# A change to a kernel

A Trainium2 kernel in raw Bass. Each change is traced through the code before it is run; then its result is given, and at the end why.

## The inputs

The reference program's inputs, by name, type and shape:

~~~text
L0_attn_inputs: float32 [8, 512, 256]
L0_attn_W_qkv: float32 [256, 4096]
L0_attn_W_out: float32 [2048, 256]
L0_ffn_alpha: float32 []
L0_ffn_w_gate: float32 [256, 8]
L0_ffn_b_gate: float32 [8]
L0_ffn_W1m: float32 [256, 1024]
L0_ffn_b1m: float32 [1024]
L0_ffn_W2m: float32 [1024, 256]
L0_ffn_b2m: float32 [256]
L0_ffn_W1e: float32 [8, 256, 1024]
L0_ffn_b1e: float32 [8, 1024]
L0_ffn_W2e: float32 [8, 1024, 256]
L0_ffn_b2e: float32 [8, 256]
L1_attn_W_write: float32 [256, 256]
L1_attn_W_read: float32 [256, 256]
L1_attn_decay: float32 [4]
L1_attn_log_alpha: float32 [4]
L1_ffn_g1: float32 [256]
L1_ffn_g2: float32 [256]
L1_ffn_wq: float32 [256, 256]
L1_ffn_wk: float32 [256, 64]
L1_ffn_wv: float32 [256, 64]
L1_ffn_wo: float32 [256, 256]
L1_ffn_gate: float32 [256, 4]
L1_ffn_w1: float32 [4, 256, 768]
L1_ffn_w2: float32 [4, 768, 256]
L1_ffn_w3: float32 [4, 256, 768]
~~~

## The kernel

This version passes the check below. Parts that the changes do not touch are left out, as marked.

~~~python
import numpy as np
import concourse.bass as bass
from concourse import mybir
from contextlib import ExitStack
F32 = mybir.dt.float32
F32R = mybir.dt.float32r
ALU = mybir.AluOpType
ACT = mybir.ActivationFunctionType
AX = mybir.AxisListType
SEQ = 512
D = 256
NP = 16
class Line:
    def __init__(self, counts):
        self.ops = []
        self.passed = {}
        self.counts = counts
        self.last = None
    def wait(self, *tokens):
        for tok in tokens:
            if tok is None:
                continue
            sem, val = tok
            if self.passed.get(sem.name, 0) < val:
                self.passed[sem.name] = val
                self.ops.append(lambda e, s=sem, v=val: e.wait_ge(s, v))
    def do(self, fn, sem=None, wait=(), by=1):
        self.wait(*wait)
        if sem is None:
            self.ops.append(fn)
            return None
        self.counts[sem.name] = self.counts.get(sem.name, 0) + by
        self.ops.append(lambda e: fn(e).then_inc(sem, by))
        self.last = (sem, self.counts[sem.name])
        return self.last
# ... lines 36 to 49 stand in the diff
        Ol_w = sb("Wol", [128, NP, D], F32R)
        Xh = sb("Xh", [128, 2, 2, SEQ], F32R)
# ... lines 52 to 62 left out
        X = sb("X", [128, 4, D])
# ... lines 64 to 71 left out
        HF = sb("HF", [128, 4])
        XM = sb("XM", [128, 2, 8])
        WG = sb("WG", [128, 2, 8])
        GT = sb("GT", [8, 7, 8])
        GI = sb("GI", [8, 8], mybir.dt.uint32)
# ... lines 77 to 82 stand in the diff
        s_out = sem("out")
        s_const = sem("const")
        s_wh, s_wl = sem("wh"), sem("wl")
        s_bn, s_rs, s_xn = sem("bn"), sem("rs"), sem("xn")
        s_xt, s_xhi, s_xlo = sem("xt"), sem("xhi"), sem("xlo")
# ... lines 88 to 91 left out
        s_s, s_ttr, s_exp, s_rc, s_nrm = sem("s"), sem("ttr"), sem("exp"), sem("rc"), sem("nrm")
        s_t, s_pta, s_ptv = sem("t"), sem("pta"), sem("ptv")
        s_pv, s_oh, s_ol = sem("pv"), sem("oh"), sem("ol")
# ... lines 95 to 101 stand in the diff
        def load_x(b):
            T["x", b] = SP.do(lambda e: e.dma_start(
                X[:, :, :], x_d[b * SEQ:(b + 1) * SEQ, :].rearrange("(t p) d -> p t d", p=128)),
                s_x[b % 2], [T.get(("xt", b - 1, 1))], by=16)
        load_x(0)
        T["id"] = SP.do(lambda e: e.dma_start(ID[:, :], id_d), s_in[1], by=16)
# ... lines 108 to 136 left out
        def split_w_lo(n):
# ... lines 138 to 140 left out
            T["wl", ch] = DVE.do(lambda e: e.tensor_tensor(lo, stage[sl], hi.bitcast(F32), ALU.subtract),
                                 s_wl, [T["w", n], T["wh", ch]])
            nxt = [m for m in range(n + 1, len(chunks)) if w_slot(m) == sl]
# ... lines 144 to 150 left out
        def norm_stats(b):
# ... lines 152 to 159 left out
            T["rs", b] = PO.do(lambda e: e.tensor_tensor(RS[:, :], RS[:, :], HF[:, :], ALU.pow), s_rs,
                               [r, T["half"]])
        def norm_apply(b):
            for i in range(4):
                T["xn", b, i] = DVE.do(lambda e, i=i: e.tensor_scalar(
                    X[:, i, :], X[:, i, :], MV[:, i, 0:1], RS[:, i:i + 1], ALU.subtract, ALU.mult), s_xn,
                    [T["rs", b]])
# ... lines 167 to 201 left out
        def three(out, stat, mov, kts, sem_, waits, first=True, last=True):
# ... lines 203 to 254 left out
        def k_two(g, h):
# ... lines 256 to 259 left out
            PO.wait(T["k2", g + h])
# ... lines 261 to 274 left out
        UNITS = [[(0, 3, 0)], [(0, 2, 0), (0, 0, 384)], [(0, 1, 0), (1, 1, 256)], [(1, 3, 0)], [(1, 2, 0), (1, 0, 384)]]
        TUNITS = [[(0, 0)], [(0, 1), (0, 3)], [(0, 2), (1, 2)], [(1, 0)], [(1, 1), (1, 3)]]
# ... lines 277 to 373 left out
                T["pt", n] = DVE.do(lambda e: e.tensor_copy(dst, bank[:, :]), s_ptv, waits)
# ... lines 375 to 426 left out
        def gate_logits():
            waits = [T["wg"]] + [T["xm", i, kt] for i in range(NB) for kt in range(2)] + proj_free()
            for kt in range(2):
                T["gl"] = PE.do(lambda e, kt=kt: e.matmul(pX[0:NB, 0:8], XM[:, kt, 0:NB], WG[:, kt, :],
                                                          start=kt == 0, stop=kt == 1), s_g, waits)
# ... lines 432 to 449 left out
            cl = dv(lambda e: e.tensor_scalar(A[:, 1:2], A[:, 0:1], 0.1, 1.0, ALU.max, ALU.min), T["al"])
# ... lines 451 to 490 left out
        for g in range(NG + 3):
            b, p = divmod(g, NP)
            for u in range(5):
# ... lines 494 to 553 left out
                if u == 2:
                    if 0 <= g - 2 < NG:
                        pv(g - 2, 0)
                    if g % 2 == 1 and 0 <= g + 1 < NG:
                        k_proj(g + 1)
                        late += [lambda g=g: (k_hi(g + 1, 0), k_hi(g + 1, 1), k_lo(g + 1, 0), k_lo(g + 1, 1),
                                             k_two(g + 1, 0), k_two(g + 1, 1))]
                if u == 3 and 0 <= g - 2 < NG:
# ... lines 562 to 600 stand in the diff
        XR = sb("XR", [128, 2, 4, D])
        SR = sb("SR", [128, 2, 4, D])
        TH = sb("TH", [128, 4, D])
        XN = sb("XN", [128, 4, D])
        BN = sb("BN", [128, 4, 6])
        MV = sb("MV", [128, 4, 2])
# ... lines 607 to 618 stand in the diff
        s_b1 = [sem(f"b1{i}") for i in range(5)]
        s_b2 = [sem(f"b2{i}") for i in range(5)]
        s_cw, s_al, s_ix, s_xn = sem("cw"), sem("al"), sem("ix"), sem("xn")
        s_xr = [sem("xr0"), sem("xr1")]
        s_sr = [sem("sr0"), sem("sr1")]
        s_o1 = [sem("o10"), sem("o11")]
        s_o2, s_th, s_x1, s_bn, s_rs, s_sq, s_r2, s_hf, s_o3 = (sem(n) for n in (
# ... lines 626 to 638 stand in the diff
        def expert(e, b, k):
            if (b, k) not in picked:
                picked[b, k] = e.value_load(IX[0:1, 8 * b + k:8 * b + k + 1], min_val=0, max_val=7)
            return picked[b, k]
        picked = {}
        def load_w1(w):
            b, k = order[w]
            free = [T.get(("stage1",)), T["ix"]]
            for c in range(4) if k == 0 else ():
                cols = slice(256 * c, 256 * c + 256)
                T["w", w, c] = SP.do(lambda e, cols=cols: e.dma_start(
                    S1[:, :, cols], w1m_d[:, cols].rearrange("(t p) n -> p t n", p=128)), s_w0[c], by=16)
                if c == 0:
                    load_x(0)
# ... lines 653 to 660 stand in the diff
                S1[:, :, :], w1e_d[bass.ds(expert(e, b, k - 1), 1), :, :].rearrange(
                    "a (t p) n -> p (a t) n", p=128)), s_w[0], free, by=16)
            for c in range(4):
                T["w", w, c] = t
            T["b1", w] = SP.do(lambda e: e.dma_start(
                B1[:, sl, :], b1e_d[bass.ds(expert(e, b, k - 1), 1), :, :].rearrange("a p n -> p (a n)")),
# ... lines 667 to 670 left out
        def load_w2(w, c=0):
            b, k = order[w]
            if k == 0:
                T["w", w, 4 + c] = SP.do(lambda e: e.dma_start(
                    S2[:, 2 * c:2 * c + 2, :], w2m_d[256 * c:256 * c + 256, :].rearrange("(t p) n -> p t n", p=128)),
                    s_w0[4 + c], by=16)
                return
            t = SP.do(lambda e: e.dma_start(
                S2[:, :, :], w2e_d[bass.ds(expert(e, b, k - 1), 1), :, :].rearrange(
                    "a (t p) n -> p (a t) n", p=128)), s_w[1], [T.get(("stage2",)), T["ix"]], by=16)
            for c in range(4):
                T["w", w, 4 + c] = t
# ... lines 683 to 687 left out
        def split(w, c):
# ... lines 689 to 696 left out
                T["wl", w, c] = DVE.do(lambda e: e.tensor_tensor(l, st, h.bitcast(F32), ALU.subtract), s_wl,
                                       [T["wh", w, c], last1])
# ... lines 699 to 706 left out
                T["wl", w, c] = DVE.do(lambda e: e.scalar_tensor_tensor(
                    out=l, in0=st, scalar=f, in1=h.bitcast(F32), op0=ALU.mult, op1=ALU.subtract), s_wl,
                    [T["wh", w, c], last2])
# ... lines 710 to 713 left out
        def mm1(n):
            w, j = divmod(n, 8)
            b, k = order[w]
            v = w if k else 0
            (h, l) = bufs(w)[0]
            js = slice(128 * j, 128 * j + 128)
            waits = [T["x", b], T["wh", v, j // 2], T["wl", v, j // 2], T.get(("ge", n - 3))]
            q = 0
            for kt in range(2):
                for a, m in ((h, Xh), (h, Xl), (l, Xh)):
                    tok = PE.do(lambda e, a=a, m=m, kt=kt, q=q: e.matmul(
                        pH[n % 3][:, :], a[:, kt, js], m[:, b % 2, kt, :], start=q == 0, stop=q == 5),
                        s_m1 if q == 5 else None, waits)
                    waits = ()
                    q += 1
            T["m1", n] = tok
        def gelu(n):
            w, j = divmod(n, 8)
            b, k = order[w]
            bi = B1[:, 4 if k == 0 else 2 * (b % 2) + k - 1, j:j + 1]
            T["ge", n] = AC.do(lambda e: e.activation(H[:, n % 3, :], pH[n % 3][:, :], ACT.Gelu_apprx_tanh, bias=bi),
                               s_ge, [T["m1", n], T["b1", w if k else 0], T.get(("hl", n - 3)), T.get(("hh", n - 3))])
        def hsplit(n):
            T["hh", n] = PO.do(lambda e: e.tensor_scalar(HH[:, n % 3, :], H[:, n % 3, :], 1.0, 1.0,
                                                         ALU.mult, ALU.mult), s_hh,
                               [T["ge", n], T.get(("m2", n - 3))])
            T["hl", n] = DVE.do(lambda e: e.tensor_tensor(HL[:, n % 3, :], H[:, n % 3, :],
                                                          HH[:, n % 3, :].bitcast(F32), ALU.subtract), s_hl,
                                [T["hh", n], T.get(("m2", n - 3))])
        def mm2(n):
            w, j = divmod(n, 8)
            b, k = order[w]
            v = w if k else 0
            (h, l) = bufs(w)[1]
            waits = [T["hh", n], T["hl", n], T["wh", v, 4 + j // 2], T["wl", v, 4 + j // 2]]
            if n % 24 == 0:
                waits.append(T.get(("yo", b - 2)))
            for i in range(4):
                ts = slice(128 * i, 128 * i + 128)
                out = pY[b % 2][i // 2][:, 256 * (i % 2):256 * (i % 2) + 256]
                for q, (a, m) in enumerate(((HH, h), (HH, l), (HL, h))):
                    st = n % 24 == 0 and i % 2 == 0 and q == 0
                    sp = n % 24 == 23 and q == 2
                    tok = PE.do(lambda e, a=a, m=m, out=out, ts=ts, st=st, sp=sp: e.matmul(
                        out, a[:, n % 3, ts], m[:, j, :], start=st, stop=sp, skip_group_check=True),
                        s_m2 if i == 3 and q == 2 else None, waits)
                    waits = ()
            T["m2", n] = tok
        def bias2(b):
            B = BB[:, b % 2, :]
            e1, e2 = 2 * (b % 2), 2 * (b % 2) + 1
            t = DVE.do(lambda e: e.scalar_tensor_tensor(out=B, in0=B2[:, e1, :], scalar=CW[:, b, 0:1],
                                                        in1=B2[:, 4, :], op0=ALU.mult, op1=ALU.add), s_bb,
                       [T["b2", 3 * b + 1], T["cw"], T["b2m"], T.get(("yo", b - 2))])
            T["bb", b] = DVE.do(lambda e: e.scalar_tensor_tensor(out=B, in0=B2[:, e2, :], scalar=CW[:, b, 1:2],
                                                                 in1=B, op0=ALU.mult, op1=ALU.add), s_bb,
                                [T["b2", 3 * b + 2], t])
        ALL = slice(0, 4)
        def y_evac(b, part=ALL):
# ... lines 773 to 777 left out
        def load_res(b):
            T["xr", b] = SP.do(lambda e: e.dma_start(
                XR[:, b % 2, :, :], x_d[b * SEQ:(b + 1) * SEQ, :].rearrange("(t p) d -> p t d", p=128)),
                s_xr[b % 2], [T.get(("x1", b - 2))], by=16)
            T["sr", b] = SP.do(lambda e: e.dma_start(
                SR[:, b % 2, :, :], s0_d[b * SEQ:(b + 1) * SEQ, :].rearrange("(t p) d -> p t d", p=128)),
                s_sr[b % 2], [T.get(("x1", b - 2))], by=16)
        def y_tanh(b, part=ALL):
# ... lines 786 to 788 left out
        def residual(b, step, part=ALL):
            Y, p = YO[:, b % 2, part, :], part.start
            if step == 0:
                T["u", b] = T["u", b, p] = DVE.do(lambda e: e.scalar_tensor_tensor(
                    out=Y, in0=TH[:, part, :], scalar=1.0, in1=Y, op0=ALU.add, op1=ALU.mult), s_x1, [T["th", b, p]])
            elif step == 1:
                T["v", b, p] = DVE.do(lambda e: e.scalar_tensor_tensor(
                    out=Y, in0=Y, scalar=0.5, in1=SR[:, b % 2, part, :], op0=ALU.mult, op1=ALU.mult), s_x1,
                    [T["u", b, p], T["sr", b]])
            else:
                T["x1", b] = T["x1", b, p] = DVE.do(lambda e: e.tensor_tensor(Y, Y, XR[:, b % 2, part, :], ALU.add),
                                                    s_x1, [T["v", b, p], T["xr", b]])
                T["y", b] = SP.do(lambda e: e.dma_start(rows(x1_d, b, part), Y), s_o1[b % 2], [T["x1", b]], by=16)
        def rows(x, b, part):
            return x[b * SEQ + 128 * part.start:b * SEQ + 128 * part.stop, :].rearrange("(t p) d -> p t d", p=128)
        def norm_stats(b, part=ALL):
# ... lines 805 to 814 left out
            T["rs", p] = PO.do(lambda e: e.tensor_tensor(RS[:, part], RS[:, part], HF[:, part], ALU.pow), s_rs,
                               [r, T["hf"]])
        def norm_apply(b, part=ALL):
            p = part.start
            for i in range(4)[part]:
                T["xn", b] = T["xn", b, p] = DVE.do(lambda e, i=i: e.tensor_scalar(
                    XN[:, i, :], YO[:, b % 2, i, :], MV[:, i, 0:1], RS[:, i:i + 1], ALU.subtract, ALU.mult), s_xn,
                    [T["rs", p], T.get(("o2", b - 1)), T.get(("sq", b - 1))])
            T["o2", b] = SP.do(lambda e: e.dma_start(rows(xn_d, b, part), XN[:, part, :]), s_o2, [T["xn", b]], by=16)
        def squares(b, part=ALL):
            p = part.start
            for i in range(4)[part]:
                T["sq", b] = T["sq", b, p] = AC.do(lambda e, i=i: e.activation(
                    TH[:, i, :], XN[:, i, :], ACT.Square, accum_out=SS[:, i:i + 1]), s_sq,
                    [T["xn", b, p], T["u", b, p], T.get(("r2a", b - 1))])
        def rms(b):
            T["r2a", b] = PO.do(lambda e: e.tensor_scalar(R2[:, b, :], SS[:, :], 1.0 / D, 1.1920928955078125e-07,
                                                          ALU.mult, ALU.add), s_r2, [T["sq", b]])
            T["r2", b] = PO.do(lambda e: e.tensor_tensor(R2[:, b, :], R2[:, b, :], HF[:, :], ALU.pow), s_r2,
# ... lines 834 to 901 stand in the diff
    tiles = [n * SEQ * 2 // 128 + 3 for _, n in GROUPS]
    return per[gr], 4 * sum(per[:gr]), tiles[gr], sum(tiles[:gr])
ROUTED = sum(4 * place(g)[0] for g in range(len(GROUPS)))
TILES = sum(place(g)[2] for g in range(len(GROUPS)))
PLAN = dict(
# ... lines 907 to 917 left out
    wo=[(90, (0,)), (91, (1,))],
    gate=[(102, ())], route=[(108, ())])
# ... lines 920 to 922 left out
D_LOAD = -20
SB, SC = tuple(range(10)), tuple(range(10))
# ... lines 925 to 940 stand in the diff
        PT = sb("PT", [128, NPT, SEQ])
        QA = sb("QA", [128, 4, 16, 64], F32R)
# ... lines 943 to 971 left out
        T1 = sb("T1", [128, 20, 16])
        T2 = sb("T2", [128, 20, 16])
        RO = sb("RO", [128, 20, 16])
        COS = sb("COS", [128, 4, 16])
# ... lines 976 to 983 left out
        R2 = sb("R2", [128, 4])
        HF = sb("HF", [128, 4])
# ... lines 986 to 1004 left out
        TR = sb("TR", [128, 4, 4])
        SM = sb("SM", [128, 3, 4])
        CB = sb("CB", [128, 4, 4])
# ... lines 1008 to 1013 stand in the diff
        s_xt, s_xh, s_xl = sem("xt"), sem("xh"), sem("xl")
        s_qkv, s_t12, s_ro, s_hi, s_lo, s_v = (sem(n) for n in ("qkv", "t12", "ro", "hi", "lo", "v"))
        s_a3, s_qt, s_kt = sem("a3"), sem("qt"), sem("kt")
        s_s, s_mx, s_m4, s_m4l, s_mt, s_ms, s_mr = (sem(n) for n in ("s", "mx", "m4", "m4l", "mt", "ms", "mr"))
        s_st, s_ex, s_mk, s_pv, s_os = (sem(n) for n in ("st", "ex", "mk", "pv", "os"))
# ... lines 1019 to 1031 stand in the diff
            return slice(b * SEQ, (b + 1) * SEQ)
        def load_tok(dst, src, b, sem_, *w):
            return SP.do(lambda e: e.dma_start(dst, src[rows(b), :].rearrange("(t p) d -> p t d", p=128)), sem_, w,
                         by=16)
        T["xa", 0] = load_tok(XA[:, :, :], xn_d, 0, s_xa)
        T["id"] = ld(0, ID[:, :], id_d)
# ... lines 1038 to 1060 left out
        s_w2 = sem("w2")
        T["msk"] = DVE.do(lambda e: e.tensor_copy(MSK[:, :], PT[:, 7, :]), s_w2, [tm])
        T["mkt"] = DVE.do(lambda e: e.tensor_copy(MKT[:, :], PT[:, 8, 0:128]), s_w2, [tn])
        T["idb"] = DVE.do(lambda e: e.tensor_copy(IDB[:, :], ID[:, :]), s_w2, [T["id"]])
        def pool(fn, sem_=s_c, *w):
            return PO.do(fn, sem_, w)
# ... lines 1067 to 1075 left out
        def split(hi, lo, st, scale, *w):
            a = PO.do(lambda e: e.tensor_scalar(hi, st, scale, 1.0, ALU.mult, ALU.mult), s_w, w)
            c = DVE.do(lambda e: e.scalar_tensor_tensor(out=lo, in0=st, scalar=scale, in1=hi.bitcast(F32),
                                                        op0=ALU.mult, op1=ALU.subtract), s_w2, (a,) + w)
            return [a, c]
# ... lines 1081 to 1117 left out
                T["xl", b, kt] = DVE.do(lambda e: e.tensor_tensor(lo, pX[m][:, :], hi.bitcast(F32), ALU.subtract),
                                        s_xl, [T["xh", b, kt], T["z1"]] + old)
# ... lines 1120 to 1212 left out
        UNITS = group(3, 2, 1, 0)
        TUNITS = group(0, 1, 2, 3)
# ... lines 1215 to 1359 left out
                T["x2", b, half] = DVE.do(lambda e: e.tensor_tensor(x, pX[m][:, :], x, ALU.add), s_x2,
                                          [tok, T["xe", b]])
# ... lines 1362 to 1403 left out
                    (lambda e: e.tensor_tensor(C2[:, :, :, :], C2[:, :, :, :], tri, ALU.mult), [T["tri"]]),
# ... lines 1405 to 1407 left out
                    (lambda e: e.tensor_scalar(MK[:, :, :], RK[:, :, :], 2.0, None, ALU.is_lt), [G(("pos", b - 1))],
                     lambda t: T.__setitem__(("mk", b), t)),
# ... lines 1410 to 1462 left out
                        (lambda e: e.tensor_copy(EI[:, :], OFF[0:1, :]), [G("zd")], lambda t: zeros(gr, t)),
# ... lines 1464 to 1508 left out
        def d_scores(b, p, u):
            n = (b * 2 + p) * 5 + u
            m = bank()
            wait = xtoks(b) + free[m]
            for q, (h, k, c) in enumerate(LUNITS[u]):
# ... lines 1514 to 1517 left out
                tok = three(pX[m][:, c:c + w], lambda kt: (XTh[r, p, s], XTl[r, p, s]),
                            lambda kt: (XTh[r, p, t], XTl[r, p, t]), (0,),
                            s_ds, wait, start=q == 0)
                wait = [tok] if u == 2 else ()
# ... lines 1522 to 1563 left out
                T["s1", b, half] = DVE.do(lambda e: e.tensor_tensor(x, pX[m][:, :], x, ALU.add), s_s1,
                                          [tok, T["xd", b]])
# ... lines 1566 to 1572 left out
        fns = dict(a1=a1, a2=a2, a3=a3, d_v=d_v, ds=d_scores, reads=d_reads, mt=m_trans, e1=e1, e2=e2, wo=e_wo,
                   gate=e_gate, route=e_route)
# ... lines 1575 to 1579 left out
        for slot, _, fn, a in sorted(want):
# ... lines 1581 to 1596 left out
        for s in range(first, max(slots) + 2):
            todo, waiting = waiting, []
# ... lines 1599 to 1602 left out
            for step in ORDER:
# ... lines 1604 to 1611 left out
                if step == "H":
                    for f in todo:
                        nxt = f()
                        if nxt:
                            waiting.append(nxt)
                if step == "V":
                    if 0 <= gc < 4 * NB:
# ... lines 1619 to 1621 left out
                        if 3 in ks:
                            waiting.append(lambda gc=gc: c_out(gc))
                    for fn, a in more.get(s, []):
                        fn(*a)
                        if fn is d_av and a[2][-1] == 3:
                            waiting.append(lambda a=a: (d_hi(a[0], a[1]), lambda: d_lo(a[0], a[1]))[1])
                if step == "M" and s in slots:
                    fn, a = slots[s]
                    waiting.append(fns[fn](*a))
# ... lines 1631 to 1651 stand in the diff
        W2l = sb("W2l", [128, 4, 6, D], F32R)
        NSG, NXS, NYS = 4, 3, 2
        SG = sb("SG", [128, NSG, 2, D])
# ... lines 1655 to 1657 left out
        S = sb("S", [128, 2, 768])
# ... lines 1659 to 1665 left out
        S1 = sb("S1", [128, 2, 2, D])
# ... lines 1667 to 1675 left out
        IX = sb("IX", [128, 32, 2], mybir.dt.uint32)
        WG = sb("WG", [128, 32, 2])
        PK = sb("PK", [1, 2, 5])
        PKI = sb("PKI", [1, 2, 5], mybir.dt.uint32)
        RWI = sb("RWI", [1, 2, 64], mybir.dt.uint32)
# ... lines 1681 to 1702 stand in the diff
        t_tt = ld(1, TT[:, :], tt_d[:, 0:64])
        t_pw = ld(2, PW[:, :], tt_d[:, 64:76])
        T["g2"] = ld(3, G2[:, :], g2_d)
        T["id"] = ld(4, ID[:, :], tt_d[:, 76:204])
        PER = 9
# ... lines 1708 to 1722 left out
        def load_w(n):
# ... lines 1724 to 1727 left out
            last = n - NSG if n >= PER + NSG else n - PER
            T["w", n] = PO.do(lambda e: e.dma_start(dst, src), s_sg[PER + (n - PER) % NSG],
                              [T["wl", last]], by=16)
        def split_w(n):
            kind = chunks[n][0]
            h, l, _ = parts(*chunks[n])
# ... lines 1734 to 1742 left out
                    T["wl", n] = DVE.do(lambda e, f=f, st=st, hk=hk, lk=lk: e.scalar_tensor_tensor(
                        out=lk, in0=st, scalar=f, in1=hk.bitcast(F32), op0=ALU.mult, op1=ALU.subtract), s_wl, w + [a])
# ... lines 1745 to 1748 left out
                    T["wl", n] = PO.do(lambda e, st=st, hk=hk, lk=lk: e.tensor_tensor(
                        lk, st, hk.bitcast(F32), ALU.subtract), s_wp, [PO.last])
# ... lines 1751 to 1755 left out
        def run(n):
            for fn, w, to in steps[:n]:
                T["step"] = DVE.do(fn, s_t, (G("step"),) + w)
                for key in to:
                    T[key] = T["step"]
            del steps[:n]
# ... lines 1762 to 1804 left out
                dv(lambda e: e.tensor_copy(c, r), T["row"])
# ... lines 1806 to 1813 left out
            dv(lambda e: e.tensor_copy(IX[:, :, :], ROW[:, :, :]), to=["ix"])
# ... lines 1815 to 1817 left out
        def load_x(t):
            g, i = tile(t)
            def go(e):
                v = e.value_load(RWI[0:1, g, i:i + 1], min_val=0, max_val=ROUTED - 128)
                return e.dma_start(XS[:, t % NXS, :], xs_d[bass.ds(v, 128), :])
            T["xs", t] = SP.do(go, s_xs[t % NXS], [G(("xt", t - NXS)), T["rwi", g]], by=16)
# ... lines 1824 to 1839 left out
            T["xl", t] = DVE.do(lambda e: e.tensor_tensor(l, src, h.bitcast(F32), ALU.subtract), s_xl,
                                [T["xh", t], G(("m1", t - 2, 2))])
        def bank(t, c):
            return pM[(3 * t + c) % NM]
        def weights(t, n):
            PE.wait(T["wl", n - 1])
            PE.ops.append(lambda e: e.wait_ge(s_wp, now[t] * (2 * PER) + 2 * n))
        def mm1(t):
            g, i = tile(t)
            if t:
                PE.wait(T["pki", g])
# ... lines 1851 to 1853 left out
            waits = [T["xh", t], T["xl", t]]
            if t == place(0)[2]:
                waits.append(T["wl", len(chunks) - 1])
            for c in range(3):
# ... lines 1858 to 1860 left out
                waits += [G(("rd", last)), G(("rd2", last))]
                q = 0
                for kt in range(2):
                    for x, w in ((Xh, WAh), (Xl, WAh), (Xh, WAl)):
                        tok = PE.do(lambda e, x=x, w=w, kt=kt, q=q, c=c: e.matmul(
                            bank(t, c)[:, :], x[:, t % 2, kt, :],
                            w[:, bass.ds(now[t], 1), kt, 512 * c:512 * c + 512].rearrange("p a b -> p (a b)"),
                            start=q == 0, stop=q == 5), s_m1 if q == 5 else None, waits)
# ... lines 1869 to 1901 left out
                T["hl", t, c] = DVE.do(lambda e, h=h, l=l, src=src: e.tensor_tensor(
                    l, src, h.bitcast(F32), ALU.subtract), s_hl, [T["hh", t, c], G(("m2", t - 2))])
        def mm2(t):
            if t == 0:
                weights(t, PER)
            waits = [T["hh", t, 1], T["hl", t, 1], G(("y", t - 1))]
            out = pY[:, 0:256]
            q = 0
            for j in range(6):
                for x, w in ((Hh, W2h), (Hl, W2h), (Hh, W2l)):
                    tok = PE.do(lambda e, x=x, w=w, j=j, q=q: e.matmul(
                        out, x[:, t % 2, j, :], w[:, bass.ds(now[t], 1), j, :].rearrange("p a b -> p (a b)"),
                        start=q == 0, stop=q == 17, skip_group_check=True), s_m2 if q == 17 else None, waits)
                    waits = []
                    q += 1
            T["m2", t] = tok
# ... lines 1918 to 1956 left out
        def gate(u, part=slice(0, 2)):
# ... lines 1958 to 1960 left out
        def finish(u, part=slice(0, 2)):
            A, R, X = (res(u, n)[:, part, :] for n in range(3))
            t = T["o1", u] = DVE.do(lambda e: e.tensor_tensor(A, A, R, ALU.mult), s_o, [T["g", u], T["res", 1, u]])
            T["o2", u] = DVE.do(lambda e: e.tensor_tensor(A, A, X, ALU.add), s_o, [t, T["res", 2, u]])
# ... lines 1965 to 1976 left out
        done = 0
        for t in range(NXS):
            load_x(t)
        for n in range(PER):
            split_w(done)
            done += 1
            if n == 2:
                PE.wait(T["pki", 0])
# ... lines 1985 to 2021 left out
        for u in range(N0, NU):
# ... lines 2023 to 2025 left out
            combine(u)
            for part in (slice(0, 1), slice(1, 2)) if u + 1 == NU else (slice(0, 2),):
# ... lines 2028 to 2039 stand in the diff
    NB = 8
    xh, xl = scratch("t_xh", [NB, 128, 2, SEQ]), scratch("t_xl", [NB, 128, 2, SEQ])
    s0, idx, cw = scratch("t_s0", [NB * SEQ, D]), scratch("t_idx", [NB, 8], mybir.dt.uint32), scratch("t_cw", [NB, 2])
    x1, xn, rs = scratch("t_x1", [NB * SEQ, D]), scratch("t_xn", [NB * SEQ, D]), scratch("t_rs", [128, NB, 4])
    s1, x2 = scratch("t_s1", [NB * SEQ, D]), scratch("t_x2", [NB * SEQ, D])
    xs, cnt = scratch("t_xs", [ROUTED, D]), scratch("t_cnt", [1, 8])
# ... lines 2046 to 2062 stand in the diff
    msk = np.where(c <= 0, 0.0, -1e30).astype(np.float32)
    mkt = np.where(np.arange(128)[None, :] >= np.arange(128)[:, None], 0.0, -1e30).astype(np.float32)
    pos = (np.arange(SEQ)[None, :] - 1 - np.arange(128)[:, None]).astype(np.float32)
    inv = (1.0 / 10000.0 ** (np.arange(0, 16, 2, dtype=np.float32) / 16)).astype(np.float32)
    fr = np.arange(SEQ, dtype=np.float32)[:, None] * inv[None, :]
    cos = np.concatenate([np.cos(fr), np.cos(fr)], 1).astype(np.float32)
    sin = np.concatenate([-np.sin(fr), np.sin(fr)], 1).astype(np.float32)
    cos = np.ascontiguousarray(cos.reshape(4, 128, 16).transpose(1, 0, 2))
    sin = np.ascontiguousarray(sin.reshape(4, 128, 16).transpose(1, 0, 2))
    tri = np.ascontiguousarray(np.broadcast_to(np.tril(np.ones((4, 4), np.float32), -1), (128, 4, 4)))
    tt = np.zeros((128, 332), np.float32)
# ... lines 2074 to 2077 left out
    return dict(tt=tt, rel=rel, msk=msk, mkt=mkt, pos=pos, cos=cos, sin=sin, tri=tri, idn=np.eye(128, dtype=np.float32))
def kernel(L0_attn_inputs, L0_attn_W_qkv, L0_attn_W_out, L0_ffn_alpha, L0_ffn_w_gate, L0_ffn_b_gate, L0_ffn_W1m,
# ... lines 2080 to 2084 left out
    def arr(a, shape=None):
        a = np.asarray(a)
        return np.ascontiguousarray(a if shape is None else a.reshape(shape))
    ins = dict(
        x=arr(L0_attn_inputs, (8 * SEQ, D)), wqkv=arr(L0_attn_W_qkv), wout=arr(L0_attn_W_out),
        alpha=arr(L0_ffn_alpha, (1, 1)), w_gate=arr(L0_ffn_w_gate), b_gate=arr(L0_ffn_b_gate),
        W1m=arr(L0_ffn_W1m), b1m=arr(arr(L0_ffn_b1m, (8, 128)).T), W2m=arr(L0_ffn_W2m), b2m=arr(L0_ffn_b2m),
        W1e=arr(L0_ffn_W1e), b1e=arr(arr(L0_ffn_b1e, (8, 8, 128)).transpose(0, 2, 1)),
        W2e=arr(L0_ffn_W2e), b2e=arr(L0_ffn_b2e), ww=arr(arr(L1_attn_W_write).T), wr=arr(arr(L1_attn_W_read).T),
        dec=arr(L1_attn_decay, (1, 4)), la=arr(L1_attn_log_alpha, (1, 4)), g1=arr(arr(L1_ffn_g1, (2, 128)).T),
        g2=arr(arr(L1_ffn_g2, (2, 128)).T), wq=arr(L1_ffn_wq), wk=arr(L1_ffn_wk), wv=arr(L1_ffn_wv),
        wo=arr(L1_ffn_wo), gate=arr(L1_ffn_gate), w1=arr(L1_ffn_w1), w2=arr(L1_ffn_w2), w3=arr(L1_ffn_w3))
    ins.update(consts())
    nc = bacc.Bacc("TRN2", target_bir_lowering=False, num_devices=1)
    A = {n: nc.dram_tensor("i_" + n, a.shape, F32, kind="ExternalInput").ap() for n, a in ins.items()}
# ... lines 2100 to 2103 left out
~~~

## The check

Each version is built for the chip and then run in the instruction-level simulator with its race detector on. The run must end, and the outputs must be finite and agree with the reference within bounds. A version can fail by a data race, a semaphore race, a deadlock, NaN or inf, wrong values, a read of memory that it has not written, or a refusal by the build. The simulator fills memory that was never written with NaN and refuses most reads of bytes that still belong to an earlier tile.

## Change 1, to the kernel above

~~~diff
--- before.py
+++ after.py
@@ -36,14 +36,37 @@
     def play(self, e):
         for op in self.ops:
             op(e)
-def phase1(nc, NB, x_d, wqkv_d, wout_d, rel_d, id_d, wg_d, bg_d, al_d, xh_d, xl_d, s0_d, idx_d, cw_d):
+class Core:
+    def __init__(self, nc):
+        self.nc = nc
+        self.lines = [Line({}) for _ in range(5)]
+        for line in self.lines:
+            line.counts = self.lines[0].counts
+        self.spare = []
+        self.taken = 0
+    def sem(self, fresh=False):
+        if self.spare and not fresh:
+            return self.spare.pop(0)
+        self.taken += 1
+        return self.nc.alloc_semaphore(name=f"s{self.taken}")
+    def sb(self, ctx, prefix):
+        return lambda name, shape, dt=F32, side="left": ctx.enter_context(
+            self.nc.sbuf_tensor(prefix + name, shape, dt, side=side))
+    def all(self):
+        return [line.last for line in self.lines[1:]]
+    def play(self):
+        with self.nc.Block() as block:
+            for run, line in zip((block.sync, block.tensor, block.vector, block.scalar, block.gpsimd), self.lines):
+                run(line.play)
+def phase1(core, NB, x_d, wqkv_d, wout_d, rel_d, id_d, wg_d, bg_d, al_d, xh_d, xl_d, s0_d, idx_d, cw_d, hooks):
     NG = NB * NP
-    counts = {}
+    nc = core.nc
+    sems = []
+    def sem(name, **kw):
+        sems.append(core.sem(**kw))
+        return sems[-1]
     with ExitStack() as ctx:
-        def sb(name, shape, dt=F32):
-            return ctx.enter_context(nc.sbuf_tensor("a_" + name, shape, dt))
-        def sem(name):
-            return nc.alloc_semaphore(name="a_" + name)
+        sb = core.sb(ctx, "a_")
         Wh = sb("Wh", [128, 2, 4096], F32R)
         Wl = sb("Wl", [128, 2, 4096], F32R)
         Oh_w = sb("Woh", [128, NP, D], F32R)
@@ -77,6 +100,7 @@
         AL = sb("AL", [8, 2])
         ps = [ctx.enter_context(nc.psum_tensor(f"a_ps{i}", [128, 512], F32)) for i in range(8)]
         pS, pT, pO, pX, pF = ps[0:2], ps[2:4], ps[4], ps[5], ps[6:8]
+        ctx.close()
         s_in = [sem(f"in{i}") for i in range(6)]
         s_x = [sem(f"x{i}") for i in range(2)]
         s_spill = [sem(f"spill{i}") for i in range(2)]
@@ -95,7 +119,7 @@
         s_xm, s_g, s_ga, s_gi, s_gs = sem("xm"), sem("g"), sem("ga"), [sem(f"gi{i}") for i in range(3)], sem("gs")
         s_g2 = sem("g2")
         s_f, s_so = sem("f"), [sem("so0"), sem("so1")]
-        SP, PE, DVE, AC, PO = (Line(counts) for _ in range(5))
+        SP, PE, DVE, AC, PO = core.lines
         T = {}
         T["half"] = PO.do(lambda e: e.memset(HF[:, :], -0.5), s_const)
         T["k2z"] = PO.do(lambda e: e.memset(K2[0:64, :, :].bitcast(F32), 0.0), s_const)
@@ -562,39 +586,36 @@
                     for kt in (1, 2, 3):
                         pv(g - 2, kt)
                     late += [lambda g=g: (o_hi(g - 2), o_lo(g - 2))]
-        SP.wait(T["store", NB - 1], T["gs"], *[T["spill", b] for b in range(NB)])
-        block = ctx.enter_context(nc.Block())
-        block.sync(SP.play)
-        block.tensor(PE.play)
-        block.vector(DVE.play)
-        block.scalar(AC.play)
-        block.gpsimd(PO.play)
-def phase2(nc, NB, xh_d, xl_d, idx_d, cw_d, al_d, w1m_d, b1m_d, w2m_d, b2m_d, w1e_d, b1e_d, w2e_d, b2e_d, x_d, s0_d,
+                for f in hooks.get((g - NG, u), ()):
+                    f(T)
+        return T, sems
+def phase2(core, NB, xh_d, xl_d, idx_d, cw_d, al_d, w1m_d, b1m_d, w2m_d, b2m_d, w1e_d, b1e_d, w2e_d, b2e_d, x_d, s0_d,
            x1_d, xn_d, rs_d):
     NT = NB * 24
     LEAD = 2
-    counts = {}
+    nc = core.nc
+    sems = []
+    def sem(name, **kw):
+        sems.append(core.sem(**kw))
+        return sems[-1]
     with ExitStack() as ctx:
-        def sb(name, shape, dt=F32):
-            return ctx.enter_context(nc.sbuf_tensor("b_" + name, shape, dt))
-        def sem(name):
-            return nc.alloc_semaphore(name="b_" + name)
+        sb = core.sb(ctx, "b_")
         Xh = sb("Xh", [128, 2, 2, SEQ], F32R)
         Xl = sb("Xl", [128, 2, 2, SEQ], F32R)
         M1h = sb("M1h", [128, 2, 1024], F32R)
         M1l = sb("M1l", [128, 2, 1024], F32R)
+        S1 = sb("S1", [128, 2, 1024])
+        S2 = sb("S2", [128, 8, D])
         M2h = sb("M2h", [128, 8, D], F32R)
         M2l = sb("M2l", [128, 8, D], F32R)
         E1h = sb("E1h", [128, 2, 2, 1024], F32R)
         E1l = sb("E1l", [128, 2, 2, 1024], F32R)
         E2h = sb("E2h", [128, 2, 8, D], F32R)
         E2l = sb("E2l", [128, 2, 8, D], F32R)
-        S1 = sb("S1", [128, 2, 1024])
-        S2 = sb("S2", [128, 8, D])
         H = sb("H", [128, 3, SEQ])
         HH = sb("HH", [128, 3, SEQ], F32R)
         HL = sb("HL", [128, 3, SEQ], F32R)
-        B1 = sb("B1", [128, 5, 8])
+        B1 = sb("B1", [128, 5, 8], side="right")
         B2 = sb("B2", [128, 5, D])
         BB = sb("BB", [128, 2, D])
         YO = sb("YO", [128, 2, 4, D])
@@ -607,12 +628,13 @@
         RS = sb("RS", [128, 4])
         SS = sb("SS", [128, 4])
         R2 = sb("R2", [128, NB, 4])
-        HF = sb("HF", [128, 4])
-        CW = sb("CW", [128, NB, 2])
-        AL = sb("AL", [128, 2])
-        IX = sb("IX", [1, NB * 8], mybir.dt.uint32)
+        HF = sb("HF", [128, 4], side="right")
+        CW = sb("CW", [128, NB, 2], side="right")
+        AL = sb("AL", [128, 2], side="right")
+        IX = sb("IX", [1, NB * 8], mybir.dt.uint32, side="right")
         ps = [ctx.enter_context(nc.psum_tensor(f"b_ps{i}", [128, 512], F32)) for i in range(7)]
         pH, pY = ps[0:3], [ps[3:5], ps[5:7]]
+        ctx.close()
         s_w = [sem(f"w{i}") for i in range(2)]
         s_w0 = [sem(f"w0{i}") for i in range(8)]
         s_x = [sem(f"x{i}") for i in range(2)]
@@ -626,13 +648,12 @@
             "o2", "th", "res", "bn", "rs", "sq", "r2", "hf", "o3"))
         s_wh, s_wl, s_a, s_bb = sem("wh"), sem("wl"), sem("a"), sem("bb")
         s_m1, s_ge, s_hh, s_hl, s_m2, s_yo = sem("m1"), sem("ge"), sem("hh"), sem("hl"), sem("m2"), sem("yo")
-        SP, PE, DVE, AC, PO = (Line(counts) for _ in range(5))
+        SP, PE, DVE, AC, PO = core.lines
         T = {}
         def load_x(b):
-            w = [T.get(("m1", (b - 2) * 24 + 23))]
+            w = [T.get(("m1", (b - 2) * 24 + 23)), *spilled[b:b + 1]]
             SP.do(lambda e: e.dma_start(Xh[:, b % 2, :, :].bitcast(F32), xh_d[b]), s_x[b % 2], w, by=16)
             T["x", b] = SP.do(lambda e: e.dma_start(Xl[:, b % 2, :, :].bitcast(F32), xl_d[b]), s_x[b % 2], by=16)
-        T["ix"] = SP.do(lambda e: e.dma_start(IX[:, :], idx_d.rearrange("b (a k) -> a (b k)", a=1)), s_ix, by=16)
         order = [(b, k) for b in range(NB) for k in range(3)]
         def src(w):
             return (order[w][0], order[w][1] - 1) if order[w][1] else None
@@ -653,8 +674,6 @@
                     T["b1", w] = SP.do(lambda e: e.dma_start(B1[:, 4, :], b1m_d), s_b1[4], by=16)
                 load_w2(w, c)
             if k == 0:
-                T["b2", w] = SP.do(lambda e: e.dma_start(B2[:, 4, :], b2m_d.partition_broadcast(128)),
-                                   s_b2[4], by=16)
                 return
             sl = 2 * (b % 2) + k - 1
             t = SP.do(lambda e: e.dma_start(
@@ -834,68 +853,74 @@
                                [T["r2a", b]])
         tail = {2: y_evac, 3: y_tanh, 5: lambda b: residual(b, 0), 6: lambda b: residual(b, 1),
                 7: lambda b: residual(b, 2), 8: norm_stats, 10: norm_apply, 11: squares, 12: rms}
-        T["hf"] = PO.do(lambda e: e.memset(HF[:, :], -0.5), s_hf)
-        T["al"] = SP.do(lambda e: e.dma_start(AL[:, 0:1], al_d.partition_broadcast(128)), s_al, by=16)
-        load_w1(0)
-        T["cw"] = SP.do(lambda e: e.dma_start(CW[:, :, :].rearrange("p b k -> p (b k)"),
-                                              cw_d.rearrange("b k -> (b k)").partition_broadcast(128)), s_cw, by=16)
-        T["a"] = DVE.do(lambda e: e.tensor_scalar(AL[:, 1:2], AL[:, 0:1], 0.1, 1.0, ALU.max, ALU.min), s_a, [T["al"]])
-        for c in (0, 4, 1, 5, 2):
-            split(0, c)
-        for n in range(-LEAD, NT):
-            if 0 <= n + LEAD < NT:
-                mm1(n + LEAD)
-                gelu(n + LEAD)
-                hsplit(n + LEAD)
-            if n < 1:
-                split(0, (6, 3, 7)[n + LEAD])
-            if n == -1:
-                load_w1(1)
-            if n == 0:
-                load_w2(1)
-            if n < 0:
-                continue
-            mm2(n)
-            w, j = divmod(n, 8)
-            b, k = order[w]
-            if n == 0:
-                T["b2m"] = DVE.do(lambda e: e.tensor_scalar(B2[:, 4, :], B2[:, 4, :], AL[:, 1:2], None, ALU.mult),
-                                  s_bb, [T["a"], T["b2", 0]])
-            if j == 0 and k == 0 and b + 1 < NB:
-                load_x(b + 1)
-            if n % 24 == 13:
-                load_res(b)
-            todo = [(w + 2, j)] if k != 1 and w else []
-            if 1 <= n < 5:
-                todo = [(1, 2 * n - 2), (1, 2 * n - 1)]
-            if 5 <= n < 13:
-                todo = [(2, n - 5)]
-            for nxt, c in todo:
-                if nxt >= len(order):
+        spilled = []
+        def loads(T1):
+            spilled[:] = [T1["spill", b] for b in range(NB)]
+            T["hf"] = PO.do(lambda e: e.memset(HF[:, :], -0.5), s_hf)
+            T["al"] = SP.do(lambda e: e.dma_start(AL[:, 0:1], al_d.partition_broadcast(128)), s_al, by=16)
+            T["ix"] = SP.do(lambda e: e.dma_start(IX[:, :], idx_d.rearrange("b (a k) -> a (b k)", a=1)), s_ix,
+                            [T1["gs"]], by=16)
+            SP.wait(T1["q", NP * NB - 1], T1["k", NP * NB - 2], T1["v", 4 * NB - 1, 3])
+            load_w1(0)
+            T["cw"] = SP.do(lambda e: e.dma_start(CW[:, :, :].rearrange("p b k -> p (b k)"),
+                                                  cw_d.rearrange("b k -> (b k)").partition_broadcast(128)), s_cw, by=16)
+            T["a"] = DVE.do(lambda e: e.tensor_scalar(AL[:, 1:2], AL[:, 0:1], 0.1, 1.0, ALU.max, ALU.min), s_a,
+                            [T["al"]])
+        def rest(T1):
+            done = core.all()
+            PE.wait(T1["pt", 5 * NP * NB - 1], T1["pt", 5 * NP * NB - 2], T1["ttr", 5 * NP * NB - 1])
+            SP.wait(*done, T1["store", NB - 1])
+            T["b2", 0] = SP.do(lambda e: e.dma_start(B2[:, 4, :], b2m_d.partition_broadcast(128)), s_b2[4], by=16)
+            for n in range(-LEAD, NT):
+                if 0 <= n + LEAD < NT:
+                    mm1(n + LEAD)
+                    gelu(n + LEAD)
+                    hsplit(n + LEAD)
+                if n == -1:
+                    load_w1(1)
+                if n == 0:
+                    load_w2(1)
+                if n < 0:
                     continue
-                split(nxt, c)
-                after = nxt + 1 if order[nxt][1] == 1 else nxt + 2
-                if after < len(order) and c in (3, 7):
-                    (load_w1, load_w2)[c == 7](after)
-            if n % 24 == 16:
-                bias2(b)
-            if b and n % 24 in tail:
-                tail[n % 24](b - 1)
-        halves = slice(0, 2), slice(2, 4)
-        for fns in ((y_evac, y_tanh), [lambda b, part, step=step: residual(b, step, part) for step in range(3)] +
-                    [norm_stats], (norm_apply, squares)):
-            for part in halves:
-                for fn in fns:
-                    fn(NB - 1, part)
-        rms(NB - 1)
-        T["o3"] = SP.do(lambda e: e.dma_start(rs_d, R2[:, :, :]), s_o3, [T["r2", NB - 1]], by=16)
-        SP.wait(*[T["y", b] for b in range(max(0, NB - 2), NB)], T["o2", NB - 1], T["o3"])
-        block = ctx.enter_context(nc.Block())
-        block.sync(SP.play)
-        block.tensor(PE.play)
-        block.vector(DVE.play)
-        block.scalar(AC.play)
-        block.gpsimd(PO.play)
+                if n == 0:
+                    PE.wait(*done)
+                mm2(n)
+                w, j = divmod(n, 8)
+                b, k = order[w]
+                if n == 0:
+                    T["b2m"] = DVE.do(lambda e: e.tensor_scalar(B2[:, 4, :], B2[:, 4, :], AL[:, 1:2], None, ALU.mult),
+                                      s_bb, [T["a"], T["b2", 0]])
+                if j == 0 and k == 0 and b + 1 < NB:
+                    load_x(b + 1)
+                if n % 24 == 13:
+                    load_res(b)
+                todo = [(w + 2, j)] if k != 1 and w else []
+                if 1 <= n < 5:
+                    todo = [(1, 2 * n - 2), (1, 2 * n - 1)]
+                if 5 <= n < 13:
+                    todo = [(2, n - 5)]
+                for nxt, c in todo:
+                    if nxt >= len(order):
+                        continue
+                    split(nxt, c)
+                    after = nxt + 1 if order[nxt][1] == 1 else nxt + 2
+                    if after < len(order) and c in (3, 7):
+                        (load_w1, load_w2)[c == 7](after)
+                if n % 24 == 16:
+                    bias2(b)
+                if b and n % 24 in tail:
+                    tail[n % 24](b - 1)
+            halves = slice(0, 2), slice(2, 4)
+            for fns in ((y_evac, y_tanh), [lambda b, part, step=step: residual(b, step, part) for step in range(3)] +
+                        [norm_stats], (norm_apply, squares)):
+                for part in halves:
+                    for fn in fns:
+                        fn(NB - 1, part)
+            rms(NB - 1)
+            T["o3"] = SP.do(lambda e: e.dma_start(rs_d, R2[:, :, :]), s_o3, [T["r2", NB - 1]], by=16)
+            T["end"] = core.all() + [T["y", b] for b in range(max(0, NB - 2), NB)] + [T["o2", NB - 1], T["o3"]]
+            return T, sems
+        return loads, lambda c: split(0, c), rest
 GROUPS = ((0, 6), (6, 2))
 def place(gr):
     per = [n * SEQ + 128 for _, n in GROUPS]
@@ -925,16 +950,17 @@
 SPV = (11, 12, 12, 12)
 ROWS = (24, 50)
 LAG = 31
-def phase3(nc, NB, xn_d, rs_d, cos_d, sin_d, msk_d, mkt_d, pos_d, id_d, tri_d, g1_d, g2_d, wq_d, wk_d, wv_d, wo_d, gate_d,
+def phase3(core, before, NB, xn_d, rs_d, cos_d, sin_d, msk_d, mkt_d, pos_d, id_d, tri_d, g1_d, g2_d, wq_d, wk_d, wv_d, wo_d, gate_d,
            ww_d, wr_d, dec_d, la_d, tt_d, s1_d, x2_d, xs_d, row_d, wgt_d, cnt_d):
     GS = 13
     NS = 4 * GS
-    counts = {}
+    nc = core.nc
+    sems = []
+    def sem(name, **kw):
+        sems.append(core.sem(**kw))
+        return sems[-1]
     with ExitStack() as ctx:
-        def sb(name, shape, dt=F32):
-            return ctx.enter_context(nc.sbuf_tensor("c_" + name, shape, dt))
-        def sem(name):
-            return nc.alloc_semaphore(name="c_" + name)
+        sb = core.sb(ctx, "c_")
         QT = sb("QT", [128, 3, 4, SEQ], F32R)
         KT = sb("KT", [128, 3, 2, 2, SEQ], F32R)
         NPT = 11
@@ -1008,6 +1034,7 @@
         ps = [ctx.enter_context(nc.psum_tensor(f"c_ps{i}", [128, 512], F32)) for i in range(8)]
         NC, NX = 2, 3
         pS, pC, pO, pX = ps[0:2], ps[2:2 + NC], ps[2 + NC], ps[3 + NC:]
+        ctx.close()
         s_ld = [sem(f"ld{i}") for i in range(20)]
         (s_c, s_w, s_tab) = (sem(n) for n in ("c", "w", "tab"))
         s_xa, s_xd, s_xe = sem("xa"), sem("xd"), sem("xe")
@@ -1019,13 +1046,15 @@
         s_e1, s_rc, s_at = (sem(n) for n in ("e1", "rc", "at"))
         s_e2, s_e2h, s_e2l, s_wo, s_x2, s_sq, s_r2, s_xr = (sem(n) for n in (
             "e2", "e2h", "e2l", "wo", "x2", "sq", "r2", "xr"))
-        s_xf, s_gl, s_g, s_ga, s_ps, s_sc, s_z = sem("xf"), sem("gl"), sem("g"), sem("ga"), sem("ps"), sem("sc"), sem("z")
+        s_xf, s_gl, s_g, s_ga, s_ps, s_sc, s_z = sem("xf"), sem("gl"), sem("g"), sem("ga"), sem("ps"), sem("sc", fresh=True), sem("z")
         s_dv, s_v2, s_ds, s_ar, s_av, s_rh, s_rl, s_dr, s_s1 = (sem(n) for n in (
             "dv", "v2", "ds", "ar", "av", "rh", "rl", "dr", "s1"))
         s_o1, s_o2, s_o3, s_o4 = (sem(n) for n in ("o1", "o2", "o3", "o4"))
-        SP, PE, DVE, AC, PO = (Line(counts) for _ in range(5))
+        SP, PE, DVE, AC, PO = core.lines
         T = {}
         G = T.get
+        for line in core.lines:
+            line.wait(*before)
         def ld(i, dst, src):
             return SP.do(lambda e: e.dma_start(dst, src), s_ld[i], by=16)
         def rows(b):
@@ -1631,21 +1660,17 @@
         while waiting:
             waiting = [f for f in [g() for g in waiting] if f]
         T["o5"] = SP.do(lambda e: e.dma_start(cnt_d, CT[:, :, :].rearrange("p a b -> p (a b)")), s_o3, [T["ct"]], by=16)
-        SP.wait(T["o5"], T["rt", NB - 1], T["o2", NB - 1], T["o1", NB - 1], T["sc", NB - 1], T["zd"])
-        block = ctx.enter_context(nc.Block())
-        block.sync(SP.play)
-        block.tensor(PE.play)
-        block.vector(DVE.play)
-        block.scalar(AC.play)
-        block.gpsimd(PO.play)
-def phase4(nc, xs_d, cnt_d, row_d, wgt_d, tt_d, x1_d, s1_d, x2_d, y_d, w1_d, w2_d, w3_d, g2_d, out_d, s_out):
+        T["end"] = core.all() + [T["o5"], T["rt", NB - 1], T["o2", NB - 1], T["o1", NB - 1], T["sc", NB - 1], T["zd"]]
+        return T, sems
+def phase4(core, before, xs_d, cnt_d, row_d, wgt_d, tt_d, x1_d, s1_d, x2_d, y_d, w1_d, w2_d, w3_d, g2_d, out_d, s_out):
     NT = TILES
-    counts = {}
+    nc = core.nc
+    sems = []
+    def sem(name, **kw):
+        sems.append(core.sem(**kw))
+        return sems[-1]
     with ExitStack() as ctx:
-        def sb(name, shape, dt=F32):
-            return ctx.enter_context(nc.sbuf_tensor("d_" + name, shape, dt))
-        def sem(name):
-            return nc.alloc_semaphore(name="d_" + name)
+        sb = core.sb(ctx, "d_")
         WAh = sb("WAh", [128, 4, 2, 1536], F32R)
         WAl = sb("WAl", [128, 4, 2, 1536], F32R)
         W2h = sb("W2h", [128, 4, 6, D], F32R)
@@ -1681,22 +1706,25 @@
         ps = [ctx.enter_context(nc.psum_tensor(f"d_ps{i}", [128, 512], F32)) for i in range(8)]
         NM = 4
         pM, pH, pX, pY = ps[0:NM], ps[4:6], ps[6], ps[7]
+        ctx.close()
         L = X1[0:1, 0, :, :].rearrange("p a b -> p (a b)")[:, 0:320].rearrange("p (a b) -> p a b", b=64)
         L3 = S1[0:1, 0, :, :].rearrange("p a b -> p (a b)")[:, 0:384].rearrange("p (m k t) -> p m k t", m=2, k=3)
         CMP = X1[:, 1, 1, 64:128].rearrange("p (a b) -> p a b", b=2)
         NCM = 4 * max(n for _, n in GROUPS)
         CM = X1[:, 1, 0, 0:8 * NCM].rearrange("p (a b c) -> p a b c", a=2, b=4)
         s_c = [sem(f"c{i}") for i in range(8)]
-        s_sg = [sem(f"sg{i}") for i in range(9 + NSG)]
+        s_sg = [sem(f"sg{i}", fresh=i >= 9) for i in range(9 + NSG)]
         s_xs = [sem(f"xs{i}") for i in range(NXS)]
         s_ys = [sem(f"ys{i}") for i in range(NYS)]
         s_rs = [[sem(f"r{n}{i}") for i in range(4)] for n in range(3)]
-        s_ga = [sem(f"ga{i}") for i in range(8)]
+        s_ga = [sem(f"ga{i}", fresh=True) for i in range(8)]
         s_wp, s_wq, s_wl, s_t, s_xt, s_xh, s_xl, s_m1, s_si, s_h, s_ht, s_hh, s_hl, s_m2, s_y, s_o, s_g = (sem(n) for n in (
             "wp", "wq", "wl", "t", "xt", "xh", "xl", "m1", "si", "h", "ht", "hh", "hl", "m2", "y", "o", "g"))
-        SP, PE, DVE, AC, PO = (Line(counts) for _ in range(5))
+        SP, PE, DVE, AC, PO = core.lines
         T = {}
         G = T.get
+        for line in core.lines:
+            line.wait(*before)
         def ld(i, dst, src):
             return SP.do(lambda e: e.dma_start(dst, src), s_c[i], by=16)
         t_cn = ld(0, CN[:, :, :].rearrange("p a b -> p (a b)"), cnt_d.partition_broadcast(128))
@@ -2028,12 +2056,6 @@
                 gate(u, part)
                 finish(u, part)
         SP.wait(*[T["out", u] for u in (NU - 2, NU - 1)])
-        block = ctx.enter_context(nc.Block())
-        block.sync(SP.play)
-        block.tensor(PE.play)
-        block.vector(DVE.play)
-        block.scalar(AC.play)
-        block.gpsimd(PO.play)
 def build(nc, A, out):
     def scratch(name, shape, dt=F32):
         return nc.dram_tensor(name, shape, dt, kind="Internal").ap()
@@ -2046,17 +2068,22 @@
     row, wgt = scratch("t_row", [128, 4 * NB, 2]), scratch("t_wgt", [128, 4 * NB, 2])
     y = [scratch(f"t_y{g}", [128 * place(g)[2], D]) for g in range(len(GROUPS))]
     s_out = [nc.alloc_semaphore(name="out0"), nc.alloc_semaphore(name="out1")]
-    with nc.cleanup_on_exit():
-        phase1(nc, NB, A["x"], A["wqkv"], A["wout"], A["rel"], A["idn"], A["w_gate"], A["b_gate"], A["alpha"],
-               xh, xl, s0, idx, cw)
-    with nc.cleanup_on_exit():
-        phase2(nc, NB, xh, xl, idx, cw, A["alpha"], A["W1m"], A["b1m"], A["W2m"], A["b2m"], A["W1e"], A["b1e"],
-               A["W2e"], A["b2e"], A["x"], s0, x1, xn, rs)
-    with nc.cleanup_on_exit():
-        phase3(nc, NB, xn, rs, A["cos"], A["sin"], A["msk"], A["mkt"], A["pos"], A["idn"], A["tri"], A["g1"], A["g2"],
-               A["wq"], A["wk"], A["wv"], A["wo"], A["gate"], A["ww"], A["wr"], A["dec"], A["la"], A["tt"], s1, x2, xs, row, wgt, cnt)
-    with nc.cleanup_on_exit():
-        phase4(nc, xs, cnt, row, wgt, A["tt"], x1, s1, x2, y, A["w1"], A["w2"], A["w3"], A["g2"], out, s_out)
+    core = Core(nc)
+    start2, split2, rest2 = phase2(core, NB, xh, xl, idx, cw, A["alpha"], A["W1m"], A["b1m"], A["W2m"], A["b2m"],
+                                   A["W1e"], A["b1e"], A["W2e"], A["b2e"], A["x"], s0, x1, xn, rs)
+    hooks = {(-1, 2): [start2]}
+    for n, c in enumerate((0, 4, 1, 5, 2, 6, 3, 7)):
+        hooks[divmod(1 + n, 5)] = [lambda T, c=c: split2(c)]
+    T1, sems = phase1(core, NB, A["x"], A["wqkv"], A["wout"], A["rel"], A["idn"], A["w_gate"], A["b_gate"], A["alpha"],
+                      xh, xl, s0, idx, cw, hooks)
+    T2, sems2 = rest2(T1)
+    core.spare += sems
+    T3, _ = phase3(core, T2["end"], NB, xn, rs, A["cos"], A["sin"], A["msk"], A["mkt"], A["pos"], A["idn"], A["tri"],
+                   A["g1"], A["g2"], A["wq"], A["wk"], A["wv"], A["wo"], A["gate"], A["ww"], A["wr"], A["dec"], A["la"],
+                   A["tt"], s1, x2, xs, row, wgt, cnt)
+    core.spare += sems2
+    phase4(core, T3["end"], xs, cnt, row, wgt, A["tt"], x1, s1, x2, y, A["w1"], A["w2"], A["w3"], A["g2"], out, s_out)
+    core.play()
 def consts():
     c = np.arange(SEQ)[None, :] - 384 - np.arange(128)[:, None]
     rel = np.where(c <= 0, c, -1e30).astype(np.float32)
~~~

### Trace

1. Hunks in order.
- `Core` is new. It holds five `Line`s sharing one `counts`, a `spare` list of semaphores, `all()` and one `play` block.
- `phase1` takes its semaphores and `sb` from the core, closes its context at once, and runs hooks at the end of each `u` trip. Its final `SP.wait` and its block go.
- `phase2` moves `S1` and `S2` ahead of `M2h`, and puts `B1`, `HF`, `CW`, `AL` and `IX` on the right side. It is divided into `loads`, `split` and `rest`. The `B2[:, 4]` load moves into `rest`.
- `phase3` and `phase4` wait on `before` on each line. `s_sc`, `s_sg[9..12]` and `s_ga` are `fresh`.
- `build` drops four `cleanup_on_exit` scopes, and recycles `sems` into phase 3 and `sems2` into phase 4.

2. Left addresses in phase 1, per partition: `Wh` is 2*4096*4 = 32768 bytes, so it covers 0..32768, and `Wl` reaches 65536. `Woh` and `Wol` take 16384 each, to 98304. `Xh` starts there.
Phase 2: `Xh` 0..8192, `Xl` to 16384, `M1h` to 24576, `M1l` to 32768, `S1` to 40960, `S2` to 49152, `M2h` to 57344, `M2l` to 65536. All eight therefore fit exactly under the old `Wh` and `Wl`.

3. Question: can `load_w1(0)` or `load_x(0)` overwrite projection weights in use? The hook runs at g = NG-1 = 127, u = 2. SP first executes `SP.wait(T1["q", NP * NB - 1], T1["k", NP * NB - 2], T1["v", 4 * NB - 1, 3])`, which names q 127, k 126 and v 31,3, the last projections by index. The early splits need `T["w", 0, c]`, whose DMA comes after that wait. The overlay is ordered by the SP wait.

4. Do the hook keys exist? `divmod(1 + n, 5)` for n = 0..7 gives (0,1), (0,2), (0,3), (0,4), (1,0), (1,1), (1,2), (1,3). `g - NG` runs to 2, so each is met after `start2` at (-1,2). The order 0,4,1,5,2,6,3,7 is the old one. `T1["gs"]` must exist by g = 127; its call is left out.

5. Small early tiles: `B1` 160 bytes, `CW` 64, `HF` 16, `AL` 8, `IX` 256, at the top of SBUF. Whether phase 1 reaches that high needs the omitted allocations. `IX` waits on `T1["gs"]`, and `CW` is issued later on SP, behind that same wait. `load_x(b)` takes `spilled[b:b + 1]`, so the DRAM spill of each batch completes first.

6. PSUM handover. `mm1(0..2)` writes banks 0..2. In phase 1 banks 0,1 are `pS` and 2,3 are `pT`. PE waits for the last `ttr` and the last two `pt` tokens. `pY` uses banks 3..6, first written by `mm2(0)`, and `PE.wait(*done)` stands before it.
`gelu(0)` writes `H` at 131072 (65536 plus four 16384-byte E tiles) after `m1` 0. PE completes matmuls in order, so old PE reads there are finished. Other engines' old accesses there lie in omitted lines. This remains a possible hazard, not a finding.

7. Recycling in general. `Line.do` computes tokens from `self.counts[sem.name]`, and `counts` is shared. A recycled semaphore thus continues from its old value and every token includes that base. `before` is `core.all()` plus the closing DMA tokens, so old increments come before new ones. Tokens are sound. Question: does any wait use a number that is not a token?

8. One does, unchanged, in phase 4:
`PE.ops.append(lambda e: e.wait_ge(s_wp, now[t] * (2 * PER) + 2 * n))`.
The threshold is absolute: 18 per expert index plus 2 per chunk. It requires `s_wp` to be zero at phase 4's start. Previously phase 4 allocated its own semaphore. Now `s_wp` is `sem("wp")` without `fresh`.

9. Which semaphore is that? Phase 2's list: `s_w` 0-1, `s_w0` 2-9, `s_x` 10-11, `s_b1` 12-16, `s_b2` 17-21, cw/al/ix/xn 22-25, `s_xr` 26-27, `s_sr` 28-29, `s_o1` 30-31, `s_o2` 32, `s_th` 33, `s_x1` 34, then 16 more, 51 in all.
Phase 3's printed non-fresh requests total 81 (20 for `s_ld`, 61 others). Phase 1's printed ones total 42 plus four omitted lines. Phase 3 should exhaust them, leaving `spare` equal to `sems2` when phase 4 starts. Leftovers, if any, would also be used semaphores and would not make `s_wp` new.

10. Phase 4 pops `s_c` 8, `s_sg[0..8]` 9, `s_xs` 3, `s_ys` 2, `s_rs` 12: 34 pops. `s_ga` and `s_sg[9..12]` are fresh and pop nothing. `wp` is the next pop, index 34, which is phase 2's `s_x1`. Its increments: batches 0..6 have three `residual` steps each, 21; batch 7 runs three steps on two halves, 6. The base is 27. Nothing clears it, because `cleanup_on_exit` is gone and `Core` has no clear.

11. Run the wait. For `now` = 0, n = 9 the threshold is 18, below 27, so it passes at once. `PE.wait(T["wl", n - 1])` still guards chunk 8 there, and its token follows the hi write (`w + [a]`), so expert 0 may be covered.
For `now` = 1, n = 9 the threshold is 36. It needs 9 Pool increments in phase 4 instead of 36. At two per chunk that is about chunk 4 of expert 0, while the tile reads expert 1's slice through `bass.ds(now[t], 1)`. For `now` = 3, n = 9 the threshold is 72, met after 45 new increments, 27 early, or about 13 chunks.
The static `T["wl", n - 1]` names only chunk n-1 < 9, the first expert. The wait for `len(chunks) - 1` is attached only at `t == place(0)[2]` = 51. Tiles of experts 1..3 in the first group therefore lack their order against Pool's writes of `WAh`, `WAl`, `W2h` and `W2l`.

12. Could other tokens supply it? `T["xl", t]` orders PE behind earlier DVE work, which helps only for chunks whose DVE split was emitted first. Chunks split wholly on Pool (`lk` under `s_wp` with `[PO.last]`) have no DVE step. The interleaving of splits with tiles is omitted, so coincidental cover cannot be ruled out. The dynamic wait is the visible ordering for later experts, and it now admits PE 27 increments too soon.

13. Other absolute counts: none printed. `s_ga`, `s_sg[9..]` and `s_sc` are fresh. Printed semaphores come to about 150 with the omitted lines estimated, under the 256 on the core, of which some are reserved. A deadlock is not suggested, since a raised base only loosens waits.

14. Weighing: the handover overlays and banks look ordered where printed. The base of 27 under an absolute threshold removes the guard on weight slices for experts 1..3. With a race detector on, the forecast is an unordered PE read against a Pool write of split weights. Wrong values rank second, if PE truly overtakes, and phase 1 tail hazards third.

Verdict before the run: it fails with a data race (chance of passing: 13 in 100).

### Result

The version failed with a data race.

~~~text
RaceCondition: Single-core race (core 0)
READ(d_WAh) without proper synchronization with prior op WRITE(d_WAh) which is Pool instruction #2100, but this READ is only synchronized with Pool instructions through #2095.
Prior Instruction I-56919 :  PL TensorScalarPtr wait:S[s134]>=16 out=[dt.float32r@d_WAh_set+3072:[[12288, 128], [1, 256]]] in=[dt.float32@d_SG_set:[[2048, 128], [1, 256]], dt.float32@d_G2_set:[[2, 128], [1, 1]], 1] op0=AluOpType.mult reverse0=False op1=AluOpType.mult reverse1=False apply_transpose=False is_tensor_scalar_addr=False is_scalar_tensor_tensor=False is_tensor_tensor_scan=False negate_second_output=False  update:S[s36]++1
Current Instruction I-26480 :  PE Matmult out=[dt.float32@d_ps3_set:[[512, 128], [1, 512]]] in=[dt.float32r@d_WAh_set:R[PE_tmp_26478][[12288, 128], [1, 512]], dt.float32r@d_Xh_set+256:[[512, 128], [1, 128]]] start_tensor_calc=True stop_tensor_calc=False tile_size=(128, 128) tile_position=(0, 0) 
~~~

## Trying a fix

Steps 8 to 11 found this. `d_WAh_set+3072` is expert 1's slice, and `S[s36]` is `s_wq`, which makes `s_wp` the recycled `s35`, formerly `s_x1`. Its base of 27 meets the absolute threshold early. A zero-based `s_wp` is needed; no other absolute wait is printed.

~~~diff
--- before.py
+++ after.py
@@ -1719,5 +1719,5 @@
         s_rs = [[sem(f"r{n}{i}") for i in range(4)] for n in range(3)]
         s_ga = [sem(f"ga{i}", fresh=True) for i in range(8)]
-        s_wp, s_wq, s_wl, s_t, s_xt, s_xh, s_xl, s_m1, s_si, s_h, s_ht, s_hh, s_hl, s_m2, s_y, s_o, s_g = (sem(n) for n in (
+        s_wp, s_wq, s_wl, s_t, s_xt, s_xh, s_xl, s_m1, s_si, s_h, s_ht, s_hh, s_hl, s_m2, s_y, s_o, s_g = (sem(n, fresh=n == "wp") for n in (
             "wp", "wq", "wl", "t", "xt", "xh", "xl", "m1", "si", "h", "ht", "hh", "hl", "m2", "y", "o", "g"))
         SP, PE, DVE, AC, PO = core.lines
~~~

A fresh `s_wp` starts at zero, so `now[t] * (2 * PER) + 2 * n` again counts only phase 4's Pool splits. The cost is one semaphore: `s134` is the first fresh staging semaphore, so `s_wp` becomes about `s146`. Later names shift by one in the recycled list, but they use tokens that carry their base. The main risk is another absolute wait, or a handover race, in a left-out line of phase 4 that this stop hid. Chance of passing: 86 in 100.

The patched version passed the check.

The run confirms that the zero start of `s_wp` cures the fault, and that no other fault stops the check; the patched version was not run on a chip. It gives up the reuse of one semaphore and adds no wait. That `S[s36]` is `s_wq`, `s_wp` was `s35` and `s134` is the first fresh staging semaphore rests on left-out lines, so each is likely, not shown; so is the base of exactly 27. No other printed place needs mending.

## Why change 1 failed

The rule comes from the code: `Line.do` returns tokens that include whatever `counts` already holds, but a wait on a bare number is correct only if its semaphore starts at the value that the number assumes, which is zero for `s_wp`. The passing kernel gave phase 4 its own `s_wp`, which protected these lines. A chip would also be exposed: the wait can admit PE before the split weights are written; whether PE overtakes Pool there depends on timing.

The trace in hindsight. Steps 8 to 11 decided it. Step 9's claim that phase 3 empties the pool rested on left-out lines. Step 11's trips with `now` = 1 and 3 at n = 9 are illustrations: the printed `weights(t, PER)` call stands under `t == 0`, and the calls for later tiles are left out. Step 12 rested on a hidden interleaving, and the message settles that no other order covers this pair. The open doubts of steps 5 and 6 about phase 1's tail lie in lines that the patched version shares; its pass settles them for the checker only.

To carry over. When semaphores are recycled between phases without a clear, look for each wait whose threshold is a constant or is computed from loop or register values instead of from the running count, and check that its semaphore starts at zero or that the threshold includes its starting count.
